# A change to a kernel

A Trainium2 kernel in Tile for eight cores. Each change is traced through the code before it is run; then its result is given, and at the end why.

## The inputs

From the reference program:

~~~python
kernel_name = 'mk_hybrid_d1_jaxref_r8_9868c2'
~~~

The reference program's inputs, by name, type and shape, before any split over the cores:

~~~text
L0_attn_a_x: bfloat16 [2, 1024, 128]
L0_attn_a_W_query: bfloat16 [128, 128]
L0_attn_a_W_key: bfloat16 [128, 128]
L0_attn_a_W_value: bfloat16 [128, 128]
L0_attn_a_W_proj: bfloat16 [128, 128]
L0_attn_a_b_proj: bfloat16 [128]
L0_attn_b_in_proj_w: bfloat16 [384, 128]
L0_attn_b_in_proj_b: bfloat16 [384]
L0_attn_b_out_w: bfloat16 [128, 128]
L0_attn_b_out_b: bfloat16 [128]
L0_ffn_Wr: bfloat16 [8, 128]
L0_ffn_br: bfloat16 [8]
L0_ffn_Wl1: bfloat16 [8, 128, 512]
L0_ffn_bl1: bfloat16 [8, 512]
L0_ffn_Wl2: bfloat16 [8, 256, 128]
L0_ffn_bl2: bfloat16 [8, 128]
L0_ffn_biases_N: bfloat16 [8]
~~~

## The kernel

This version passes the check below. Parts that the changes do not touch are left out, as marked.

~~~python
import numpy as np
import ml_dtypes
import concourse.bass as bass
import concourse.tile as tile
from concourse import mybir
from contextlib import ExitStack
from concourse.libnrt import (
    TRN2_NUM_CORES_PER_NODE,
    PhysicalAddress,
    get_dma_mask_from_physical,
    logical_to_physical_core_id,
)
from concourse.kernels.custom_comms.operand import DstId, remote_transfer
F32 = mybir.dt.float32
BF16 = mybir.dt.bfloat16
F16 = mybir.dt.float16
AF = mybir.ActivationFunctionType
ALU = mybir.AluOpType
AX = mybir.AxisListType
BIG = -1.0e30
P = 128
COMBOS = (
# ... lines 23 to 28 left out
def input_shard_spec():
    return {"L0_attn_a_x": ("core_a", None, None)}
def _bf(a):
    return np.asarray(a, dtype=np.float32).astype(ml_dtypes.bfloat16)
# ... lines 33 to 112 left out
def kernel(tc, ins, outs):
    with ExitStack() as st:
        _body(st, tc, ins, outs)
def _body(st, tc, ins, outs):
# ... lines 117 to 127 left out
    pp = st.enter_context(tc.psum_pool(name="pp", bufs=1))
    uid = [0]
    tiles = {}
    slow = [False]
    def T(shape, dt, name):
        if name not in tiles:
            tiles[name] = sb.tile(shape, dt, name=name)
        return tiles[name]
    def ptile(bank, n, dt):
        uid[0] += 1
        return pp.tile([P, n * (512 if dt == F32 else 1024)], dt, tag="q%d" % uid[0], name="q%d" % uid[0], offset=2048 * bank)
    flip = [0]
    def PS():
        flip[0] ^= 1
        return ptile(2 * (1 - flip[0]), 2, F32)
    BANK = {"k": 4, "v": 5, "a0": 6, "a1": 7}
    def PB(tag, dt=F32):
        return ptile(BANK.get(tag, tag), 1, dt)
    nc.scalar.preload_act_table_set("natural_log_exp_and_others")
# ... lines 147 to 206 left out
    every = nc.dram_tensor("every", [2, 1024, 128], BF16)
# ... lines 208 to 211 left out
    identf = cf[:, 0:128]
    def qsel(g, e):
        o = 256 + 128 * (2 * g + e)
        return cst[:, o:o + 128]
# ... lines 216 to 231 left out
    for e in range(2):
        nc.gpsimd.tensor_copy(wqp[:, :, e, :, 8 * e:8 * e + 8], wq_v[:, :, :, e])
    def ln_mv(xt, n, name, mid=None):
        stats = T([P, n, 6], F32, name + "_st")
        mv = T([P, n, 2], F32, name + "_mv")
        ve = T([P, n], F32, name + "_ve")
        for i in range(n):
            nc.vector.bn_stats(stats[:, i], xt[:, i])
        if mid:
            mid()
        for i in range(n):
            nc.vector.bn_aggr(mv[:, i], stats[:, i])
        nc.vector.tensor_scalar(ve[:], mv[:, :, 1], 1e-5, None, ALU.add)
        return mv, ve
    def ln_rstd(ve, n, name):
        rstd = T([P, n], F32, name + "_rs")
        nc.gpsimd.tensor_tensor(rstd[:], ve[:], nhalf[:, 0:n], ALU.pow)
        return rstd
    def ln_stats_act(xt, name):
        mv, ve = ln_mv(xt, 2, name)
        rstd = T([P, 2], F32, name + "_rs")
        nc.scalar.activation(rstd[:], ve[:], AF.Ln)
        nc.scalar.activation(rstd[:], rstd[:], AF.Exp, scale=-0.5)
        return mv, rstd
    def ln_stats(xt, n, name):
        mv, ve = ln_mv(xt, n, name)
        return mv, ln_rstd(ve, n, name)
    def norm(eng, o, i, mv, rstd, k):
        eng.tensor_scalar(o, i, mv[:, k, 0:1], rstd[:, k:k + 1], ALU.subtract, ALU.mult)
# ... lines 261 to 264 left out
    kT = T([P, 2, 1024], F16, "kT")
    def mm(o, l, r, start):
        nc.tensor.matmul(o, lhsT=l, rhs=r, start=start, stop=True, skip_group_check=True)
    def xflat(k):
        return xT[:, k:k + 2].rearrange("p k q -> p (k q)")
    def wk_g(g):
        return wkp[:, g].rearrange("p r c -> p (r c)")
    def aug_k(ps, col):
        for g in range(2):
            mm(ps[:, 256 * g:256 * g + 256], ksel, rows[:, col:col + 256], g == 0)
    def ln_norm(src, k, mv, rstd, eng=None):
        for i in range(2):
            norm(eng or nc.vector, xh[:, k + i], src[:, i], mv, rstd, i)
    def tview(pv):
        return pv[:, 256:384].bitcast(F16)
    def tpos(pv, k):
        for i in range(2):
            nc.tensor.transpose(tview(pv)[:, 128 * i:128 * i + 128], xh[:, k + i], idh[:])
    def tevac(pv, k):
        nc.vector.tensor_copy(xflat(k), tview(pv))
    def k_mm(ps, k):
        for g in range(2):
            mm(ps[:, 256 * g:256 * g + 256], wk_g(g), xflat(k), False)
    def v_mm(pv, k):
        for i in range(2):
            mm(pv[:, 128 * i:128 * i + 128], xT[:, k + i], wv[:], True)
    def v_view(pv, lo=0, hi=P):
        return pv[lo:hi, 0:256].rearrange("p (k h d) -> p k h d", k=2, h=16)
    def kv_evac(ps, pv, c):
        nc.vector.tensor_copy(kT[:, :, 256 * c:256 * c + 256], ps[:].rearrange("p (g q) -> p g q", g=2))
        nc.vector.tensor_copy(va[:, 2 * c:2 * c + 2, :, 0:8], v_view(pv))
    def xmc(c):
        return xm[:, 2 * c:2 * c + 2]
    isq8 = float(1.0 / np.sqrt(8.0))
    def diag_mask():
        ps = PS()
        for a in range(2):
            nc.tensor.matmul(ps[:, 512 * a:512 * a + 512].rearrange("p (n c) -> p n c", n=4), lhsT=ident,
                             rhs=msk[:].unsqueeze(1).broadcast_to([P, 4, 128]), start=True, stop=False, skip_group_check=True)
        return ps
    def diag_s(pts, t, ps):
        pv = ps[:].rearrange("p (a g e s q) -> p a g e s q", a=2, g=2, e=2, s=2)
        for a in range(2):
            r = 2 * t + a
            for s in range(4):
                par, p = s % 2, s // 2
                for g in range(2):
                    nc.tensor.matmul(pv[64 * par:64 * par + 64, a, g, :, p], lhsT=kO[32 * r:32 * r + 32, g, 64 * s:64 * s + 64],
                                     rhs=qT[32 * r:32 * r + 32, g, :, 64 * s:64 * s + 64], start=False, stop=True,
                                     tile_position=(32 * r, 64 * par), skip_group_check=True)
        pt = wk.tile([P, 2, 2, 2, 2, 64], BF16, tag="pt%d" % t, name="ptd")
        nc.scalar.activation(pt[:].rearrange("p a g e s q -> p (a g e s q)"), ps[:], AF.Exp, scale=isq8)
# ... lines 317 to 319 left out
    def q_aug():
        psq = [PB(2), PB(3)]
        for g in range(2):
            for e in range(2):
                mm(psq[g][:, 256 * e:256 * e + 256], qsel(g, e), rows[:, 1280:1536], e == 0)
        return psq
    def q_mm(psq):
        for g in range(2):
            for e in range(2):
                mm(psq[g][:, 256 * e:256 * e + 256], wqp[:, g, e].rearrange("p r c -> p (r c)"), xflat(8), False)
    gps = PB("a1")
    for i in range(9):
        mm(gps[:], zz[:, 0:128], zz[:], True)
    for i in range(2):
        mm(gps[:, 128 * i:128 * i + 128], wqkv[:, i], wqkv[:, i], True)
    psq = q_aug()
    pk, pv = PB("k"), PB("v")
    aug_k(pk, 1024)
    k0 = PB("a0")
    aug_k(k0, 0)
    gsb = T([P, 2, 128], BF16, "gsb")
# ... lines 341 to 346 left out
    def bound():
        nc.vector.tensor_tensor(gsb[:], gps[:, 0:256].rearrange("p (i c) -> p i c", i=2), blk[:, 0:1].broadcast_to([P, 2, 128]), ALU.mult)
        mm(gps[:, 256:384], gsb[:, 0], gsb[:, 1], True)
        junkf = T([P, 128], BF16, "junkf")
        with nc.allow_low_precision(reason="bound"):
            nc.scalar.activation(junkf[:], gps[:, 256:384], AF.Square, accum_out=ssq[:])
        ln_norm(xo16, 8, mvo, rso)
    mv0, ve0 = ln_mv(xmc(0), 2, "ln0", bound)
    rs0 = ln_rstd(ve0, 2, "ln0")
    tpos(pv, 8)
    for g in range(2):
        mm(gps[:, 384 + g:385 + g], blk[:, 1 + g], ssq[:], True)
    tevac(pv, 8)
    nc.vector.tensor_scalar(safe[:, 0:2], gps[:, 384:386], 49.0, None, ALU.is_le)
    v0 = PB("a1")
    mk0 = diag_mask()
    for i in range(2):
        mm(v0[:], zz[:, 0:128], zz[:], True)
    mv1, rs1 = ln_stats(xmc(1), 2, "ln1")
    ln_norm(xmc(1), 2, mv1, rs1, nc.gpsimd)
    q_mm(psq)
    ln_norm(xmc(0), 0, mv0, rs0)
    nc.scalar.activation(qT[:, 0].rearrange("p e q -> p (e q)"), psq[0][:, 0:512], AF.Copy, scale=safe[:, 0:1])
    k_mm(pk, 8)
    nc.vector.tensor_scalar(qT[:, 1].rearrange("p e q -> p (e q)"), psq[1][:, 0:512], safe[:, 1:2], None, ALU.mult)
    nc.scalar.copy(kO[:].rearrange("p g q -> p (g q)"), pk[:])
    tpos(v0, 0)
    tevac(v0, 0)
    mv2, rs2 = ln_stats(xmc(2), 2, "ln2")
    ln_norm(xmc(2), 4, mv2, rs2, nc.gpsimd)
    def attn_pair(u, g, fill=()):
        pts = []
        for t in range(2):
            ps = PS()
            pv = ps[:].rearrange("p (a e q) -> p a e q", a=2, e=2)
            for a in range(2):
                r = 2 * t + a
                for kb, c0, s0, s1 in COMBOS[u]:
                    w = 64 * (s1 - s0)
                    nc.tensor.matmul(pv[:, a, :, c0:c0 + w], lhsT=kT[32 * r:32 * r + 32, g, 128 * kb:128 * kb + 128],
                                     rhs=qT[32 * r:32 * r + 32, g, :, 64 * s0:64 * s1], start=True, stop=True,
                                     tile_position=(32 * r, 0))
            pt = wk.tile([P, 2, 2, 256], BF16, tag="pt%d" % t, name="pt")
            nc.scalar.activation(pt[:].rearrange("p a e q -> p (a e q)"), ps[:], AF.Exp, scale=isq8)
            pts.append(pt)
            if fill:
                fill[t]()
        return pts
    def pv_pair(u, g, pts):
        for t in range(2):
            for kb, c0, s0, s1 in COMBOS[u]:
                w = 64 * (s1 - s0)
                for a in range(2):
                    for e in range(2):
                        jj = 2 * a + e
                        h = 8 * g + 4 * t + jj
                        nc.tensor.matmul(acc[g][32 * jj:32 * jj + 9, t, 64 * s0:64 * s1], lhsT=va[:, kb, h, 0:9],
                                         rhs=pts[t][:, a, e, c0:c0 + w], start=False, stop=False,
                                         tile_position=(0, 32 * jj), skip_group_check=True)
    def diag_pv(pts, ts=(0, 1)):
        for t in ts:
            for g in range(2):
                for s in range(4):
                    par, p = s % 2, s // 2
                    for a in range(2):
                        for e in range(2):
                            jj = 2 * a + e
                            h = 8 * g + 4 * t + jj
                            nc.tensor.matmul(acc[g][32 * jj:32 * jj + 9, t, 64 * s:64 * s + 64], lhsT=vo[:, par, p, h, 0:9],
                                             rhs=pts[t][:, a, g, e, p], start=False, stop=False,
                                             tile_position=(0, 32 * jj), skip_group_check=True)
    acc = []
    def zero_acc():
        a_ = [PB("a0"), PB("a1")]
        for b in range(2):
            mm(a_[b][:], zz[:, 0:128], zz[:], True)
        acc[:] = [t_[:].rearrange("p (t q) -> p t q", t=2) for t_ in a_]
    def keep(t_, n):
        for i in range(n):
            mm(t_[:], zz[:, 0:128], zz[:], True)
    dpt = []
    diag_s(dpt, 0, mk0)
    k_mm(k0, 0)
    nc.vector.tensor_copy(kT[:, :, 0:256], k0[:].rearrange("p (g q) -> p g q", g=2))
    diag_s(dpt, 1, diag_mask())
    v_mm(pv, 8)
    keep(pk, 1)
    ch = {}
    def fill_a(c):
        def f():
            ch[c] = (PB("k"), PB("v"))
            k_, v_ = ch[c]
            keep(k_, 1)
            aug_k(k_, 256 * c)
            tpos(v_, 2 * c)
            tevac(v_, 2 * c)
        return f
    def fill_b(c):
        def f():
            k_, v_ = ch[c]
            k_mm(k_, 2 * c)
            v_mm(v_, 2 * c)
            kv_evac(k_, v_, c)
        return f
    def fill_v():
        v_mm(v0, 0)
        keep(pk, 2)
        for par in range(2):
            nc.vector.tensor_copy(vo[64 * par:64 * par + 64, par, :, :, 0:8], v_view(pv, 64 * par, 64 * par + 64))
        nc.vector.tensor_copy(va[:, 0:2, :, 0:8], v_view(v0))
    def fill_z():
        zero_acc()
        diag_pv(dpt, (0,))
    p00 = attn_pair(0, 0, (fill_v, fill_a(1)))
    mv3, rs3 = ln_stats(xmc(3), 2, "ln3")
    ln_norm(xmc(3), 6, mv3, rs3, nc.gpsimd)
    p01 = attn_pair(0, 1, (fill_b(1), lambda: keep(v0, 2)))
    p10 = attn_pair(1, 0, (fill_a(2), fill_b(2)))
    def pv_(u, g, p):
        return lambda: pv_pair(u, g, p)
    p11 = attn_pair(1, 1, (fill_z, lambda: diag_pv(dpt, (1,))))
    bl2 = T([8, 128], F16, "bl2")
    nc.vector.tensor_scalar(bl2[:], bl2b[:], 0.5, None, ALU.mult)
    wr2 = T([8, 2, 128], F32, "wr2")
    wrl = T([8, 1], F32, "wrl")
    nc.vector.tensor_copy(wrl[:], wr8[:, 127:128])
    for k in range(2):
        nc.vector.tensor_scalar(wr2[:, k], wr8[:], wrl[:], None, ALU.subtract)
    nc.vector.tensor_copy(wr2[:, 0, 127:128], brr[:, 0:1])
    nc.vector.tensor_tensor(wr2[:, 1, 127:128], brr[:, 0:1], brr[:, 1:2], ALU.add)
# ... lines 477 to 479 left out
    bsq = T([P, 2, 129], F32, "bsq")
    nc.gpsimd.tensor_tensor(bsq[:, :, 0:128], wi[:, 0:2], wi[:, 0:2], ALU.mult)
    nc.gpsimd.tensor_tensor(bsq[:, :, 128], bi16[:, 0:2], bi16[:, 0:2], ALU.mult)
    for k in range(1, 3):
        nc.vector.tensor_scalar(wih[:, k], wi[:, k], wil[:, k:k + 1], None, ALU.subtract)
    nc.vector.tensor_copy(wih[:, 1:3, 127], bi16[:, 1:3])
    bss = T([P, 2], BF16, "bss")
    with nc.allow_low_precision(reason="bound"):
        nc.vector.tensor_reduce(bss[:], bsq[:], AX.X, ALU.add)
    nc.vector.tensor_scalar(wih[:, 3], wo[:], 2.0, None, ALU.mult)
    cb = T([P, 128], F32, "cb")
    nc.vector.tensor_scalar(cb[:], bo[:], 2.0, None, ALU.mult)
    idq = T([P, 128], F16, "idq")
    nc.vector.tensor_scalar(idq[:], idh[:], 0.5, None, ALU.mult)
    bad1 = T([P, 1], F32, "bad1")
    nc.vector.memset(bad1[:], 1.0)
    xo = T([P, 2, 128], F32, "xo")
    for k in range(2):
        nc.gpsimd.tensor_tensor(xo[:, k], xo16[:, k], bproj[:], ALU.add)
    wproj = T([P, 128], F16, "wproj")
    nc.gpsimd.tensor_copy(wproj[:], wproj16[:])
    xf1 = T([P, 2, 128], F32, "xf1")
    xf2 = T([P, 2, 128], F32, "xf2")
    xh3 = T([P, 2, 128], F16, "xh3")
    vb = T([P, 2, 8, 17], BF16, "vb")
    for t_ in (xf1, xf2, xh3):
        nc.gpsimd.memset(t_[:, :, 127:128], 1.0)
    nc.gpsimd.memset(vb[:, :, :, 16:17], 1.0)
    def q_wih():
        if slow[0]:
            nc.vector.tensor_scalar(wih[:, 0], wi[:, 0], wil[:, 0:1], None, ALU.subtract)
            nc.vector.tensor_copy(wih[:, 0, 127:128], bi16[:, 0:1])
        else:
            nc.vector.tensor_scalar(wih[:, 0], wi[:, 0], wil[:, 0:1], safe[:, 2:3], ALU.subtract, ALU.mult)
            nc.vector.tensor_tensor(wih[:, 0, 127:128], bi16[:, 0:1], safe[:, 2:3], ALU.mult)
    wrT = T([P, 16], F32, "wrT")
    bpr = T([P, 2], F32, "bpr")
    def wr_t():
        ps = PB("k")
        for k in range(2):
            nc.tensor.transpose(ps[:, 8 * k:8 * k + 8], wr2[:, k], identf[0:8, 0:8])
        mm(ps[:, 16:18], blk[:, 3], bss[:], True)
        nc.vector.tensor_copy(wrT[:], ps[:, 0:16])
        nc.vector.tensor_copy(bpr[:], ps[:, 16:18])
        nc.vector.tensor_scalar(safe[:, 2:3], bpr[:, 0:1], bpr[:, 1:2], 5.2, ALU.mult, ALU.is_le)
        q_wih()
    wiT = T([P, 4, 128], F16, "wiT")
    wq3 = T([P, 2, 128], F16, "wq3")
    nc.vector.memset(wq3[:], 0.0)
    def wi_t(n):
        ps = PB("v", F16)
        for k in range(n):
            nc.tensor.transpose(ps[:, 128 * k:128 * k + 128], wih[:, k], idh[:])
        nc.vector.tensor_copy(wiT[:, 0:n].rearrange("p k c -> p (k c)"), ps[:, 0:128 * n])
        for e in range(2):
            nc.vector.tensor_copy(wq3[:, e].rearrange("p (r e c) -> p r e c", r=4, e=2)[:, :, e],
                                  wiT[:, 0].rearrange("p (r e c) -> p r e c", r=4, e=2)[:, :, e])
    p40 = attn_pair(4, 0, (fill_a(3), pv_(0, 0, p00)))
    p41 = attn_pair(4, 1, (fill_b(3), pv_(0, 1, p01)))
    w1 = T([P, 8, 512], F16, "w1")
    for i in range(4):
        nc.vector.tensor_tensor(w1[:, 2 * i:2 * i + 2], w1b[:, 2 * i:2 * i + 2], w1r[:, 2 * i:2 * i + 2], ALU.subtract)
    p20 = attn_pair(2, 0, (pv_(1, 0, p10), pv_(1, 1, p11)))
    wr_t()
    p21 = attn_pair(2, 1, (pv_(4, 0, p40), pv_(4, 1, p41)))
    wi_t(4)
    p30 = attn_pair(3, 0, (pv_(2, 0, p20), pv_(2, 1, p21)))
    p31 = attn_pair(3, 1, (pv_(3, 0, p30), lambda: None))
    jbank = [None]
    def junk(bank):
        if not slow[0]:
            jbank[0] = PB(bank)
    def warm(n):
        for i in range(0 if slow[0] else n):
            mm(jbank[0][:, 0:512], zz[:, 0:128], zz[:], True)
    ctxT = T([P, 4, 256], BF16, "ctxT")
    rl = T([P, 2, 2, 8], F32, "rl")
    cn = T([P, 2, 128], F16, "cn")
    def sel(g, bank):
        ps = PB(bank)
        for qt in range(2):
            for f in range(2):
                o = 72 * qt + 36 * f
                nc.tensor.matmul(ps[:, o:o + 36], lhsT=ctxT[:, 2 * g + f, 128 * qt:128 * qt + 128], rhs=selt, start=True, stop=True)
        cv = ps[:, 0:144].rearrange("p (k h d) -> p k h d", k=2, d=9)
        nc.vector.reciprocal(rl[:, g], cv[:, :, :, 8])
        nc.vector.tensor_tensor(cn[:, :, 64 * g:64 * g + 64].rearrange("p k (h d) -> p k h d", d=8), cv[:, :, :, 0:8],
                                rl[:, g].unsqueeze(3).broadcast_to([P, 2, 8, 8]), ALU.mult)
    def tposed(src, name, bank, eng=None):
        ps = PB(bank, F16)
        for k in range(2):
            nc.tensor.transpose(ps[:, 128 * k:128 * k + 128], src[:, k], idh[:])
        o = T([P, 256], F16, name)
        (eng or nc.vector.tensor_copy)(o[:], ps[:, 0:256])
        return o
    x2 = T([P, 2, 128], F32, "x2")
    ps2 = [None]
    def resid(ps, res):
        for k in range(2):
            mm(ps[:, 128 * k:128 * k + 128], identf, res[:, k], k == 0)
    def tail(acc, between):
        junk(0)
        nc.vector.tensor_copy(ctxT[:, 0:2], acc[0])
        between()
        nc.scalar.copy(ctxT[:, 2:4], acc[1])
        warm(1)
        sel(0, "k")
        warm(1)
        sel(1, "v")
        ps2[0] = PB(2)
        resid(ps2[0], xo)
        cnT = tposed(cn, "cnT", "k")
        warm(1)
        for k in range(2):
            mm(ps2[0][:, 128 * k:128 * k + 128], cnT[:, 128 * k:128 * k + 128], wproj[:], False)
        warm(7)
    tail(acc, pv_(3, 1, p31))
    def ln_late(xin, name):
        stats = T([P, 2, 6], F32, name + "_st")
        mv = T([P, 2, 2], F32, name + "_mv")
        ve = T([P, 2], F32, name + "_ve")
        rstd = T([P, 2], F32, name + "_rs")
        for k in range(2):
            nc.vector.bn_stats(stats[:, k], xin[:, 128 * k:128 * k + 128])
        for k in range(2):
            nc.vector.bn_aggr(mv[:, k], stats[:, k])
        nc.vector.tensor_scalar(ve[:], mv[:, :, 1], 1e-5, None, ALU.add)
        nc.scalar.activation(rstd[:], ve[:], AF.Ln)
        nc.scalar.activation(rstd[:], rstd[:], AF.Exp, scale=-0.5)
        return mv, rstd
    def ffn(xin, res, xf, nm, last):
        nc.scalar.copy(res[:].rearrange("p k d -> p (k d)"), xin[:, 0:256])
        mv, rstd = ln_late(xin, nm)
        if last and not slow[0]:
            nc.vector.tensor_copy(flag[:], pfl[0][0:1, 0:1])
        nc.scalar.preload_act_table_set("silu_and_others")
        for k in range(2):
            norm(nc.vector, xf[:, k, 0:127], xin[:, 128 * k:128 * k + 127], mv, rstd, k)
        xfT = T([P, 256], F32, nm + "xfT")
        xbT = T([P, 256], F16, nm + "xbT")
        tps = [PB("k"), PB("v")]
        for k in range(2):
            nc.tensor.transpose(tps[k][:, 0:128], xf[:, k], identf)
        yo = PB(7)
        resid(yo, res)
        for k in range(2):
            nc.vector.tensor_copy(xbT[:, 128 * k:128 * k + 128], tps[k][:, 0:128])
            nc.scalar.copy(xfT[:, 128 * k:128 * k + 128], tps[k][:, 0:128])
        sa = T([P, 8, 512], F32, nm + "sa")
        gt = T([P, 8, 2, 256], F16, nm + "gt")
        ysb = T([P, 4, 2, 2, 128], F16, nm + "ysb")
        ew = T([P, 2, 8], F16, nm + "ew")
        dg = T([P, 2, 8, 128], F16, nm + "dg")
        bt = {}
        yt = {}
        def pe_a(e):
            ps = PB(e % 2)
            for m in range(2):
                nc.tensor.matmul(ps[:, 256 * m:256 * m + 256], lhsT=w1[:, e, 128 * m:128 * m + 128], rhs=xbT[:], start=True, stop=True)
            nc.scalar.activation(sa[:, e], ps[:], AF.Silu)
        def pe_b(e):
            bt[e] = PB(2 + e % 2)
            for m in range(2):
                nc.tensor.matmul(bt[e][:, 256 * m:256 * m + 256], lhsT=w1[:, e, 256 + 128 * m:384 + 128 * m], rhs=xbT[:], start=True, stop=True)
        def dve_g(e):
            nc.vector.tensor_tensor(gt[:, e].rearrange("p m q -> p (m q)"), bt[e][:], sa[:, e], ALU.mult)
        def pe_y(e):
            if e >= 6:
                yt[e] = PB(e - 6)
            elif e % 2 == 0:
                yt[e // 2] = PB(4 + e // 2)
            for k in range(2):
                c = 128 * k + (256 * (e % 2) if e < 6 else 0)
                o = (yt[e] if e >= 6 else yt[e // 2])[:, c:c + 128]
                for m in range(2):
                    nc.tensor.matmul(o, lhsT=gt[:, e, m, 128 * k:128 * k + 128], rhs=w2[:, e, m], start=(m == 0), stop=(m == 1), skip_group_check=True)
        def y_evac(i):
            nc.scalar.copy(ysb[:, i].rearrange("p e k d -> p (e k d)"), yt[i][:])
        pe_a(0)
        pe_b(0)
        pe_a(1)
        rt = PB("a0")
        for k in range(2):
            nc.tensor.matmul(rt[:, 16 * k:16 * k + 16], lhsT=xfT[:, 128 * k:128 * k + 128], rhs=wrT[:], start=True, stop=True)
        pe_b(1)
        dve_g(0)
# ... lines 666 to 668 left out
        pe_y(0)
        m8 = T([P, 2, 8], F32, nm + "m8")
        mk = T([P, 2, 8], F32, nm + "mk")
        ms = T([P, 2, 8], F32, nm + "ms")
        sm = T([P, 2], F32, nm + "sm")
        dd = T([P, 2, 8], F32, nm + "dd")
        sc = T([P, 2, 2, 8], F32, nm + "sc")
        nc.vector.tensor_copy(sc[:], rt[:, 0:32].rearrange("p (k b e) -> p k b e", k=2, b=2))
        dve_g(1)
        for k in range(2):
            nc.vector.max(m8[:, k], sc[:, k, 1])
        for k in range(2):
            nc.vector.scalar_tensor_tensor(ms[:, k], sc[:, k, 1], m8[:, k, 1:2], sc[:, k, 0], ALU.is_ge, ALU.mult, accum_out=sm[:, k:k + 1])
        nc.vector.tensor_tensor(mk[:], sc[:, :, 1], m8[:, :, 1:2].broadcast_to([P, 2, 8]), ALU.is_ge)
        nc.vector.scalar_tensor_tensor(dd[:], sm[:].unsqueeze(2).broadcast_to([P, 2, 8]), -0.5, sc[:, :, 0], ALU.mult, ALU.add)
        nc.scalar.activation(dd[:], dd[:], AF.Tanh)
        pe_b(3)
        pe_y(1)
        pe_a(4)
        dve_g(2)
        nc.vector.scalar_tensor_tensor(ew[:], dd[:], 1.0, mk[:], ALU.add, ALU.mult)
        for k in range(2):
            nc.gpsimd.tensor_tensor(dg[:, k], idq[:].unsqueeze(1).broadcast_to([P, 8, 128]),
                                    ew[:, k].unsqueeze(2).broadcast_to([P, 8, 128]), ALU.mult)
        pe_b(4)
        pe_y(2)
        pe_a(5)
        te = rt[:, 128:256].bitcast(F16)
        for k in range(2):
            nc.tensor.transpose(te[0:8, 128 * k:128 * k + 128], ew[:, k], idh[:])
        ewT = T([8, 256], F16, nm + "ewT")
        dve_g(3)
        pe_b(5)
        pe_y(3)
        nc.scalar.copy(ewT[:], te[0:8, 0:256])
        pe_a(6)
        dve_g(4)
# ... lines 706 to 713 left out
        pe_y(5)
        def pe_d(e, ks=(0, 1)):
            for k in ks:
                mm(yo[:, 128 * k:128 * k + 128], dg[:, k, e], ysb[:, e // 2, e % 2, k], False)
        for k in range(2):
            mm(yo[:, 128 * k:128 * k + 128], ewT[:, 128 * k:128 * k + 128], bl2[:], False)
        pe_y(6)
        dve_g(7)
        y_evac(2)
        nc.vector.tensor_copy(ysb[:, 3, 0].rearrange("p k d -> p (k d)"), yt[6][:, 0:256])
        for e in range(4):
            pe_d(e)
        pe_y(7)
        nc.scalar.copy(ysb[:, 3, 1, 0], yt[7][:, 0:128])
        nc.vector.tensor_copy(ysb[:, 3, 1, 1], yt[7][:, 128:256])
        for e in range(4, 6):
            pe_d(e)
        for k in range(2):
            for e in (6, 7):
                pe_d(e, (k,))
        if not last:
            nc.scalar.preload_act_table_set("natural_log_exp_and_others")
        return yo
    x3 = T([P, 2, 128], F32, "x3")
    yps = [None]
    badA = T([P, 35], F32, "badA")
    clA = T([P, 32], F32, "clA")
    rlf = rl[:].rearrange("p g k h -> p (g k h)")
    def check(r, cl, bad):
        nc.vector.tensor_scalar(cl, r, 1.0e-37, 1.0e30, ALU.max, ALU.min)
        nc.vector.tensor_tensor(bad, cl, r, ALU.not_equal)
    def split_max(mx, hl, sc):
        nc.vector.tensor_scalar(hl(0), mx, -1.0 / sc, None, ALU.mult)
        nc.vector.scalar_tensor_tensor(mx, hl(0), sc, mx, ALU.mult, ALU.add)
        nc.vector.tensor_scalar(hl(1), mx, -1.0, None, ALU.mult)
    def max_a():
        psq = q_aug()
        q_mm(psq)
        for g in range(2):
            nc.vector.tensor_copy(qT[:, g].rearrange("p e q -> p (e q)"), psq[g][:, 0:512])
        lm = T([P, 2, 128], BF16, "lm")
        nc.vector.memset(lm[:], BIG)
        for p in range(2):
            for par in range(2):
                lo = 64 * par
                nc.vector.tensor_copy(lm[lo:lo + 64, p, lo:lo + 64], msk[lo:lo + 64, 64 * p:64 * p + 64])
        mx = T([P, 2, 16], F32, "mxa")
        mo = T([P, 2, 16], F32, "moa")
        hl = T([P, 2, 2, 16], F16, "hla")
        n = 0
        for g in range(2):
            for e in range(2):
                for r in range(4):
                    for qt in range(2):
# ... lines 768 to 770 left out
                        for c in range(2):
                            nc.tensor.matmul(ps[:, 512 * c:512 * c + 512], lhsT=lq, rhs=kT[32 * r:32 * r + 32, g, 512 * c:512 * c + 512],
                                             start=True, stop=True, tile_position=(32 * r, 0))
                        nc.tensor.matmul(ps[:, 1024:1152], lhsT=lm[:, qt], rhs=ident, start=True, stop=False, skip_group_check=True)
                        nc.tensor.matmul(ps[:, 1024:1152], lhsT=lq, rhs=kO[32 * r:32 * r + 32, g, 128 * qt:128 * qt + 128],
                                         start=False, stop=True, tile_position=(32 * r, 0), skip_group_check=True)
                        i = 4 * (2 * g + e) + r
                        for par in range(2):
                            sl = slice(64 * par, 64 * par + 64)
                            nc.vector.tensor_reduce(mx[sl, qt, i:i + 1], ps[sl, 0:256 * (2 * qt + par + 1)], AX.X, ALU.max)
                        nc.vector.tensor_reduce(mo[:, qt, i:i + 1], ps[:, 1024:1152], AX.X, ALU.max)
        nc.vector.tensor_tensor(mx[:], mx[:], mo[:], ALU.max)
        split_max(mx[:], lambda h: hl[:, :, h], 1024.0)
        selA = T([32, 4, 4, 32], F16, "selA")
        nc.vector.memset(selA[:], 0.0)
        for h in range(2):
            nc.vector.tensor_copy(selA[:, :, :, 25 + h], cst[0:32, 16 * h:16 * h + 16].rearrange("p (g r) -> p g r", g=4))
        ps = PB(6, F16)
        mt = T([32, 256], F16, "mta")
        for qt in range(2):
            nc.tensor.transpose(ps[0:32, 128 * qt:128 * qt + 128], hl[:, qt].rearrange("p h i -> p (h i)"), idh[:])
        nc.vector.tensor_copy(mt[:], ps[0:32, 0:256])
        for g in range(2):
            ps = PB(7)
            for e in range(2):
                nc.tensor.matmul(ps[:, 256 * e:256 * e + 256], lhsT=selA[:, 2 * g + e].rearrange("p r c -> p (r c)"), rhs=mt[:], start=True, stop=True)
            qv = qT[:, g].rearrange("p e q -> p (e q)")
            nc.vector.tensor_tensor(qv, qv, ps[:], ALU.add)
    def max_b(qb, kb_):
        mx = T([P, 4, 4], F32, "mxb")
        for r in range(4):
            ps = PB(r)
            for e in range(2):
                for s in range(4):
                    par, p = s % 2, s // 2
                    o = 128 * e + 64 * p
                    nc.tensor.matmul(ps[64 * par:64 * par + 64, o:o + 64], lhsT=qb[32 * r:32 * r + 32, e, 64 * s:64 * s + 64],
                                     rhs=kb_[32 * r:32 * r + 32, 64 * s:64 * s + 64], start=True, stop=True, tile_position=(32 * r, 64 * par))
            nc.vector.tensor_reduce(mx[:, r], ps[:, 0:256].rearrange("p (c k) -> p c k", c=4), AX.X, ALU.max)
        hl = T([P, 4, 32], BF16, "hlb")
        nc.vector.memset(hl[:], 0.0)
        split_max(mx[:], lambda h: hl[:, :, 4 * h:4 * h + 4], 1.0)
        ps = PB(4, BF16)
        mT = T([P, 128], BF16, "mTb")
        nc.tensor.transpose(ps[:, 0:128], hl[:].rearrange("p r c -> p (r c)"), ident)
        nc.vector.tensor_copy(mT[:], ps[:, 0:128])
        s4 = T([P, 4], F32, "s4b")
        selB = T([P, 4, 64], BF16, "selB")
        nc.vector.tensor_reduce(s4[:], cst[:, 0:128].rearrange("p (r w) -> p r w", w=32)[:, :, 0:8].rearrange("p r (h c) -> p c r h", h=2), AX.XY, ALU.add)
        nc.vector.tensor_copy(selB[:], s4[:].unsqueeze(2).broadcast_to([P, 4, 64]))
        return mT, selB
    ps4 = [None]
    pfl = [None]
    x4 = T([P, 2, 128], F32, "x4")
    x3c = T([P, 2, 128], F32, "x3c")
    def attn_b():
        mv, rstd = ln_late(yps[0], "lnb")
        if not slow[0]:
            check(rlf, clA[:], badA[:, 0:32])
        for k in range(2):
            norm(nc.vector, xh3[:, k, 0:127], yps[0][:, 128 * k:128 * k + 127], mv, rstd, k)
        nc.scalar.copy(x3[:].rearrange("p k d -> p (k d)"), yps[0][:, 0:256])
        for k in range(2):
            nc.gpsimd.tensor_tensor(x3c[:, k], x3[:, k], cb[:], ALU.add)
        x3T = tposed(xh3, "x3T", "k")
        warm(1)
        pq, pk, pv = PB("v"), PB("a0"), PB("a1")
        for e in range(2):
            mm(pq[:, 256 * e:256 * e + 256], wq3[:, e], x3T[:], e == 0)
        mm(pk[:, 0:256], wiT[:, 1], x3T[:], True)
        for k in range(2):
            mm(pv[:, 128 * k:128 * k + 128], x3T[:, 128 * k:128 * k + 128], wiT[:, 2], True)
        warm(2)
        qb = T([P, 2, 256], F16, "qb")
        nc.scalar.copy(qb[:].rearrange("p e q -> p (e q)"), pq[:])
        kb_ = T([P, 256], F16, "kb_")
        nc.vector.tensor_copy(kb_[:], pk[:, 0:256])
        nc.vector.tensor_copy(vb[:, :, :, 0:16], pv[:, 0:256].rearrange("p (k h d) -> p k h d", k=2, h=8))
        if slow[0]:
            mT, selB = max_b(qb, kb_)
        pb = []
        for t in range(2):
            ps = PS()
            pw = ps[:].rearrange("p (a c) -> p a c", a=2)[:, :, 0:256].rearrange("p a (e s q) -> p a e s q", e=2, s=2)
            for s in range(4):
                for a in range(2):
                    r = 2 * t + a
                    par, p = s % 2, s // 2
                    nc.tensor.matmul(pw[64 * par:64 * par + 64, a, :, p], lhsT=kb_[32 * r:32 * r + 32, 64 * s:64 * s + 64],
                                     rhs=qb[32 * r:32 * r + 32, :, 64 * s:64 * s + 64], start=True, stop=True,
                                     tile_position=(32 * r, 64 * par))
                    if slow[0]:
                        for e in range(2):
                            nc.tensor.matmul(pw[64 * par:64 * par + 64, a, e, p], lhsT=selB[32 * r:32 * r + 32, 2 * e + p],
                                             rhs=mT[32 * r:32 * r + 32, 64 * par:64 * par + 64], start=False, stop=True,
                                             tile_position=(32 * r, 64 * par), skip_group_check=True)
            pt = T([P, 2, 2, 2, 64], BF16, "pb%d" % t)
            nc.scalar.activation(pt[:].rearrange("p a e s q -> p a (e s q)"), ps[:].rearrange("p (a c) -> p a c", a=2)[:, :, 0:256], AF.Exp, scale=0.25)
            pb.append(pt)
        junk("v")
        warm(3)
        ovt = [PB("k"), PB("a1")]
        ov = [o_[:, 0:272].rearrange("p (k h d) -> p k h d", k=2, h=8) for o_ in ovt]
        for t in range(2):
            for a in range(2):
                for e in range(2):
                    h = 4 * t + 2 * a + e
                    for s in range(4):
                        par, p = s % 2, s // 2
                        lo = 64 * par
                        nc.tensor.matmul(ov[par][lo:lo + 64, p, h], lhsT=pb[t][lo:lo + 64, a, e, p], rhs=vb[lo:lo + 64, p, h],
                                         start=True, stop=True, tile_position=(lo, lo))
        warm(4)
        ps4[0] = PB(2)
        resid(ps4[0], x3c)
        rlb = T([P, 2, 8], F32, "rlb")
        cb16 = T([P, 2, 128], F16, "cb16")
        for par in range(2):
            sl = slice(64 * par, 64 * par + 64)
            nc.vector.reciprocal(rlb[sl], ov[par][sl, :, :, 16])
            nc.vector.tensor_tensor(cb16[sl].rearrange("p k (h d) -> p k h d", h=8), ov[par][sl, :, :, 0:16],
                                    rlb[sl].unsqueeze(3).broadcast_to([64, 2, 8, 16]), ALU.mult)
        cbT = tposed(cb16, "cbT", "a0")
        warm(1)
        if not slow[0]:
            bad = T([P, 1], F32, "bad")
            nc.vector.tensor_scalar(badA[:, 32:35], safe[:], 0.5, None, ALU.is_lt)
            nc.vector.tensor_reduce(bad[:], badA[:], AX.X, ALU.max)
        for k in range(2):
            mm(ps4[0][:, 128 * k:128 * k + 128], cbT[:, 128 * k:128 * k + 128], wiT[:, 3], False)
        if not slow[0]:
            pfl[0] = PB(7)
            nc.tensor.matmul(pfl[0][0:1, 0:1], lhsT=bad[:], rhs=bad1[:], start=True, stop=True)
        junk(0)
        warm(7)
    def rest():
        yps[0] = ffn(ps2[0], x2, xf1, "f1", False)
        junk(1)
        warm(7)
        attn_b()
    rest()
    col = st.enter_context(tc.collective(replica_groups=[list(range(8))], shared_outs=[every[:, :, :]], sems=1))
    flag = T([1, 1], mybir.dt.int32, "flag")
    mine = T([P, 2, 128], BF16, "mine")
    def final():
        y2 = ffn(ps4[0], x4, xf2, "f2", True)
        nc.scalar.copy(mine[:, 0], y2[:, 0:128])
        nc.vector.tensor_copy(mine[:, 1], y2[:, 128:256])
    final()
    fr = nc.values_load(flag[0:1, 0:1], min_val=0, max_val=1 << 20)
    with tc.If(fr != 0, preferred_fallthrough_block=False):
        slow[0] = True
        nc.scalar.preload_act_table_set("natural_log_exp_and_others")
        q_wih()
        wi_t(1)
        max_a()
        zero_acc()
        dpt = []
        for t in range(2):
            diag_s(dpt, t, diag_mask())
        diag_pv(dpt)
        for u in range(5):
            for g in range(2):
                pv_pair(u, g, attn_pair(u, g))
        tail(acc, lambda: None)
        rest()
        final()
    sched.close()
    NODE = TRN2_NUM_CORES_PER_NODE
    phys = [[logical_to_physical_core_id(lg, par, trn_type="TRN2") for lg in range(NODE)] for par in range(2)]
    ev = every[:, :, :].rearrange("b (p r) d -> b r p d", p=2)
    for arm in tc.SwitchCoreId([mybir.EngineType.Pool], n=2 * NODE):
        ph = phys[arm.node_id_4 & 1]
        rank = arm.logical % 8
        base = (arm.logical % NODE) - rank
        masks = [get_dma_mask_from_physical(ph[base + r], ph[base]) for r in range(8)]
        to = PhysicalAddress.from_phys(ph[base])
        b, c = rank // 4, rank % 4
        r0, r1 = 32 + 64 * c, 288 + 64 * c
        moves = [(mine[0:64], ev[b, r0:r0 + 64])]
        if c < 3:
            moves.append((mine[64:128], ev[b, r1:r1 + 64]))
        else:
            moves.append((mine[64:96], ev[b, r1:r1 + 32]))
            moves.append((mine[96:128, 0], every[b, r1 + 32:r1 + 64]))
            moves.append((mine[96:128, 1], every[b, 0:32]))
        pieces = [([s_], [bass.Dst(d_, rid=to.rid, pnc=to.pnc, write_sem=col.sems[0].sem)]) for s_, d_ in moves]
        col.remote_dma_fused([bass.RemoteDMATransfer(dma_engine_mask=masks[rank], pieces=pieces)])
        if rank == 0:
# ... lines 960 to 962 left out
~~~

## The check

Each version is built for the chip and then run in the instruction-level simulator with its race detector on. The run must end, and the outputs must be finite and agree with the reference within bounds. A version can fail by a data race, a semaphore race, a deadlock, NaN or inf, wrong values, a read of memory that it has not written, or a refusal by the build. The simulator fills memory that was never written with NaN and refuses most reads of bytes that still belong to an earlier tile. Tile gives a tile its slot at its first write; tiles of one tag take their slots in the order in which the code first writes them, while other ready work may be reordered; a deadlock over slots is found when the kernel is built.

## Change 1, to the kernel above

~~~diff
--- before.py
+++ after.py
@@ -544,7 +544,15 @@
     p21 = attn_pair(2, 1, (pv_(4, 0, p40), pv_(4, 1, p41)))
     wi_t(4)
     p30 = attn_pair(3, 0, (pv_(2, 0, p20), pv_(2, 1, p21)))
-    p31 = attn_pair(3, 1, (pv_(3, 0, p30), lambda: None))
+    ps2 = [None]
+    yps = [None]
+    def resid(ps, res):
+        for k in range(2):
+            mm(ps[:, 128 * k:128 * k + 128], identf, res[:, k], k == 0)
+    def fill_r():
+        ps2[0] = PB("v")
+        resid(ps2[0], xo)
+    p31 = attn_pair(3, 1, (pv_(3, 0, p30), fill_r))
     jbank = [None]
     def junk(bank):
         if not slow[0]:
@@ -572,11 +580,6 @@
         o = T([P, 256], F16, name)
         (eng or nc.vector.tensor_copy)(o[:], ps[:, 0:256])
         return o
-    x2 = T([P, 2, 128], F32, "x2")
-    ps2 = [None]
-    def resid(ps, res):
-        for k in range(2):
-            mm(ps[:, 128 * k:128 * k + 128], identf, res[:, k], k == 0)
     def tail(acc, between):
         junk(0)
         nc.vector.tensor_copy(ctxT[:, 0:2], acc[0])
@@ -585,14 +588,16 @@
         warm(1)
         sel(0, "k")
         warm(1)
-        sel(1, "v")
-        ps2[0] = PB(2)
-        resid(ps2[0], xo)
-        cnT = tposed(cn, "cnT", "k")
+        sel(1, 1)
+        cnT = tposed(cn, "cnT", 2)
         warm(1)
-        for k in range(2):
-            mm(ps2[0][:, 128 * k:128 * k + 128], cnT[:, 128 * k:128 * k + 128], wproj[:], False)
-        warm(7)
+        yps[0] = PB(7)
+        for i, t_ in enumerate((ps2[0], yps[0])):
+            if i:
+                resid(t_, xo)
+            for k in range(2):
+                mm(t_[:, 128 * k:128 * k + 128], cnT[:, 128 * k:128 * k + 128], wproj[:], False)
+        warm(4)
     tail(acc, pv_(3, 1, p31))
     def ln_late(xin, name):
         stats = T([P, 2, 6], F32, name + "_st")
@@ -607,8 +612,7 @@
         nc.scalar.activation(rstd[:], ve[:], AF.Ln)
         nc.scalar.activation(rstd[:], rstd[:], AF.Exp, scale=-0.5)
         return mv, rstd
-    def ffn(xin, res, xf, nm, last):
-        nc.scalar.copy(res[:].rearrange("p k d -> p (k d)"), xin[:, 0:256])
+    def ffn(xin, yo, xf, nm, last):
         mv, rstd = ln_late(xin, nm)
         if last and not slow[0]:
             nc.vector.tensor_copy(flag[:], pfl[0][0:1, 0:1])
@@ -617,11 +621,10 @@
             norm(nc.vector, xf[:, k, 0:127], xin[:, 128 * k:128 * k + 127], mv, rstd, k)
         xfT = T([P, 256], F32, nm + "xfT")
         xbT = T([P, 256], F16, nm + "xbT")
-        tps = [PB("k"), PB("v")]
+        tps = [PB(4), PB(3)]
         for k in range(2):
             nc.tensor.transpose(tps[k][:, 0:128], xf[:, k], identf)
-        yo = PB(7)
-        resid(yo, res)
+        warm(1)
         for k in range(2):
             nc.vector.tensor_copy(xbT[:, 128 * k:128 * k + 128], tps[k][:, 0:128])
             nc.scalar.copy(xfT[:, 128 * k:128 * k + 128], tps[k][:, 0:128])
@@ -735,7 +738,6 @@
             nc.scalar.preload_act_table_set("natural_log_exp_and_others")
         return yo
     x3 = T([P, 2, 128], F32, "x3")
-    yps = [None]
     badA = T([P, 35], F32, "badA")
     clA = T([P, 32], F32, "clA")
     rlf = rl[:].rearrange("p g k h -> p (g k h)")
@@ -821,7 +823,6 @@
         return mT, selB
     ps4 = [None]
     pfl = [None]
-    x4 = T([P, 2, 128], F32, "x4")
     x3c = T([P, 2, 128], F32, "x3c")
     def attn_b():
         mv, rstd = ln_late(yps[0], "lnb")
@@ -829,23 +830,23 @@
             check(rlf, clA[:], badA[:, 0:32])
         for k in range(2):
             norm(nc.vector, xh3[:, k, 0:127], yps[0][:, 128 * k:128 * k + 127], mv, rstd, k)
-        nc.scalar.copy(x3[:].rearrange("p k d -> p (k d)"), yps[0][:, 0:256])
-        for k in range(2):
-            nc.gpsimd.tensor_tensor(x3c[:, k], x3[:, k], cb[:], ALU.add)
         x3T = tposed(xh3, "x3T", "k")
         warm(1)
-        pq, pk, pv = PB("v"), PB("a0"), PB("a1")
+        pq, pk, pv = [PB(5), PB(4)], PB(6), PB(3)
+        qb = T([P, 2, 256], F16, "qb")
+        kb_ = T([P, 256], F16, "kb_")
         for e in range(2):
-            mm(pq[:, 256 * e:256 * e + 256], wq3[:, e], x3T[:], e == 0)
+            mm(pq[e][:, 0:256], wq3[:, e], x3T[:], True)
         mm(pk[:, 0:256], wiT[:, 1], x3T[:], True)
         for k in range(2):
             mm(pv[:, 128 * k:128 * k + 128], x3T[:, 128 * k:128 * k + 128], wiT[:, 2], True)
-        warm(2)
-        qb = T([P, 2, 256], F16, "qb")
-        nc.scalar.copy(qb[:].rearrange("p e q -> p (e q)"), pq[:])
-        kb_ = T([P, 256], F16, "kb_")
-        nc.vector.tensor_copy(kb_[:], pk[:, 0:256])
+        nc.scalar.copy(qb[:, 0], pq[0][:, 0:256])
+        nc.vector.tensor_copy(qb[:, 1], pq[1][:, 0:256])
+        nc.scalar.copy(kb_[:], pk[:, 0:256])
         nc.vector.tensor_copy(vb[:, :, :, 0:16], pv[:, 0:256].rearrange("p (k h d) -> p k h d", k=2, h=8))
+        nc.scalar.copy(x3[:].rearrange("p k d -> p (k d)"), yps[0][:, 0:256])
+        for k in range(2):
+            nc.gpsimd.tensor_tensor(x3c[:, k], x3[:, k], cb[:], ALU.add)
         if slow[0]:
             mT, selB = max_b(qb, kb_)
         pb = []
@@ -867,45 +868,49 @@
             pt = T([P, 2, 2, 2, 64], BF16, "pb%d" % t)
             nc.scalar.activation(pt[:].rearrange("p a e s q -> p a (e s q)"), ps[:].rearrange("p (a c) -> p a c", a=2)[:, :, 0:256], AF.Exp, scale=0.25)
             pb.append(pt)
-        junk("v")
-        warm(3)
-        ovt = [PB("k"), PB("a1")]
-        ov = [o_[:, 0:272].rearrange("p (k h d) -> p k h d", k=2, h=8) for o_ in ovt]
+        ovb = ((4, 5), (0, 1))
+        ovt = [[PB(c) for c in ovb[0]], None]
+        rlb = T([P, 2, 8], F32, "rlb")
+        cb16 = T([P, 2, 128], F16, "cb16")
         for t in range(2):
-            for a in range(2):
-                for e in range(2):
-                    h = 4 * t + 2 * a + e
-                    for s in range(4):
-                        par, p = s % 2, s // 2
-                        lo = 64 * par
-                        nc.tensor.matmul(ov[par][lo:lo + 64, p, h], lhsT=pb[t][lo:lo + 64, a, e, p], rhs=vb[lo:lo + 64, p, h],
-                                         start=True, stop=True, tile_position=(lo, lo))
-        warm(4)
+            if t:
+                ovt[1] = [PB(c) for c in ovb[1]]
+            ov = [o_[:, 0:136].rearrange("p (k h d) -> p k h d", k=2, h=4) for o_ in ovt[t]]
+            for par in range(2):
+                lo = 64 * par
+                for p in range(2):
+                    for a in range(2):
+                        for e in range(2):
+                            h = 2 * a + e
+                            nc.tensor.matmul(ov[par][lo:lo + 64, p, h], lhsT=pb[t][lo:lo + 64, a, e, p], rhs=vb[lo:lo + 64, p, 4 * t + h],
+                                             start=True, stop=True, tile_position=(lo, lo))
+            for par in range(2):
+                sl = slice(64 * par, 64 * par + 64)
+                hs = slice(4 * t, 4 * t + 4)
+                nc.vector.reciprocal(rlb[sl, :, hs], ov[par][sl, :, :, 16])
+                nc.vector.tensor_tensor(cb16[sl, :, 64 * t:64 * t + 64].rearrange("p k (h d) -> p k h d", h=4), ov[par][sl, :, :, 0:16],
+                                        rlb[sl, :, hs].unsqueeze(3).broadcast_to([64, 2, 4, 16]), ALU.mult)
         ps4[0] = PB(2)
         resid(ps4[0], x3c)
-        rlb = T([P, 2, 8], F32, "rlb")
-        cb16 = T([P, 2, 128], F16, "cb16")
-        for par in range(2):
-            sl = slice(64 * par, 64 * par + 64)
-            nc.vector.reciprocal(rlb[sl], ov[par][sl, :, :, 16])
-            nc.vector.tensor_tensor(cb16[sl].rearrange("p k (h d) -> p k h d", h=8), ov[par][sl, :, :, 0:16],
-                                    rlb[sl].unsqueeze(3).broadcast_to([64, 2, 8, 16]), ALU.mult)
-        cbT = tposed(cb16, "cbT", "a0")
+        yps[0] = PB(7)
+        resid(yps[0], x3c)
+        cbT = tposed(cb16, "cbT", 6)
+        junk(0)
         warm(1)
         if not slow[0]:
             bad = T([P, 1], F32, "bad")
             nc.vector.tensor_scalar(badA[:, 32:35], safe[:], 0.5, None, ALU.is_lt)
             nc.vector.tensor_reduce(bad[:], badA[:], AX.X, ALU.max)
-        for k in range(2):
-            mm(ps4[0][:, 128 * k:128 * k + 128], cbT[:, 128 * k:128 * k + 128], wiT[:, 3], False)
+        for t_ in (ps4[0], yps[0]):
+            for k in range(2):
+                mm(t_[:, 128 * k:128 * k + 128], cbT[:, 128 * k:128 * k + 128], wiT[:, 3], False)
         if not slow[0]:
-            pfl[0] = PB(7)
+            pfl[0] = PB(3)
             nc.tensor.matmul(pfl[0][0:1, 0:1], lhsT=bad[:], rhs=bad1[:], start=True, stop=True)
-        junk(0)
         warm(7)
     def rest():
-        yps[0] = ffn(ps2[0], x2, xf1, "f1", False)
-        junk(1)
+        yps[0] = ffn(ps2[0], yps[0], xf1, "f1", False)
+        junk(2)
         warm(7)
         attn_b()
     rest()
@@ -913,7 +918,7 @@
     flag = T([1, 1], mybir.dt.int32, "flag")
     mine = T([P, 2, 128], BF16, "mine")
     def final():
-        y2 = ffn(ps4[0], x4, xf2, "f2", True)
+        y2 = ffn(ps4[0], yps[0], xf2, "f2", True)
         nc.scalar.copy(mine[:, 0], y2[:, 0:128])
         nc.vector.tensor_copy(mine[:, 1], y2[:, 128:256])
     final()
@@ -932,6 +937,7 @@
         for u in range(5):
             for g in range(2):
                 pv_pair(u, g, attn_pair(u, g))
+        fill_r()
         tail(acc, lambda: None)
         rest()
         final()
~~~

### Trace

1. The hunks, in order.
 - p31: `ps2`, `yps` and `resid` move up. `fill_r` opens `PB("v")` (bank 5) and adds `xo`.
 - `x2` and the old `resid` go.
 - `tail`: `sel(1, 1)` goes to bank 1, `cnT` to bank 2, a second sum `yps[0] = PB(7)` is added, and `warm(4)` replaces `warm(7)`.
 - `ffn`: takes `yo` as an argument; `res` and its copy go; `tps` are banks 4 and 3; one `warm(1)` is added.
 - The later `yps = [None]` and `x4` go.
 - `attn_b`, first half: `pq` becomes banks 5 and 4, `pk` 6, `pv` 3; the x3 copy moves later.
 - `attn_b`, second half: `ov` is split per t, in banks (4,5) and (0,1); `ps4` in bank 2, a copy `yps[0]` in bank 7, `cbT` in 6, `pfl` in 3, `junk(0)` earlier.
 - `rest` uses `junk(2)`; `final` passes `yps[0]`; the slow branch calls `fill_r()`.

2. Names. `ps2`, `yps`, `resid` and `fill_r` stand before p31; `xo` and `identf` are older. `def ffn(xin, yo, xf, nm, last)` matches both calls: `ffn(ps2[0], yps[0], xf1, "f1", False)` and `ffn(ps4[0], yps[0], xf2, "f2", True)`. In the printed lines nothing still uses `x2`, `x4` or `res` as a tile inside `ffn`. Lines 666-668 and 706-713 are left out and are not guessed at.

3. Bank 5 around `fill_r`. The latest earlier bank-5 tiles are `fill_b(3)`'s `v_`, read by `kv_evac`, and `wi_t(4)`'s tile, read into `wiT`. Both have their last accessor before `fill_r` in the code. After it, the printed code takes no bank 5 until `pe_y(2)` with `PB(4 + 1)`. `PS()` takes banks 0-3 and `acc` takes 6 and 7. So `ps2` lives from p31 to the `norm` calls in `ffn`, which precede `pe_y(2)`. No cycle.

4. Accumulation bits in banks 5 and 7. `resid` does k=0 with start True, which clears the whole bank's bits, then k=1 with start False, which overwrites columns 128:256. The Trainium skill's PSUM page states that a later start=False matmul then adds. Does another start=True fall in the bank before the `wproj` sum? Bank 5: none by step 3. Bank 7: `resid(t_, xo)` and the two `mm(..., False)` are consecutive on that tile.

5. Bank 7 in `tail`. `acc[1]` is bank 7. It is written last by `between()` = `pv_pair(3, 1)` and read by `nc.scalar.copy(ctxT[:, 2:4], acc[1])`, both before `yps[0] = PB(7)`. Its last reader precedes the new tile's first write in the code, and `sel(1, 1)` needs that copy anyway. Closed.

6. Other banks of `tail`. `junk(0)` takes bank 0, `sel(0)` 4, `sel(1)` 1, `cnT` 2. The p31 score tiles in (0,1) and (2,3) end with their Exp reads, which `pv_pair(3, 1)` needs before `acc` is complete. The junk tile is kept through `warm(4)` and the new `warm(1)` in `ffn`; `pe_a(0)` with `PB(0)` comes after that. No use follows a successor on the bank.

7. `ffn`, first call. xin is bank 5, yo bank 7. `tps` in 4 and 3: bank 4 held `sel(0)`, read; bank 3 held scores, read. `pe_a` uses 0/1, `pe_b` 2/3, `rt` 6, `yt` 4, 5, 6, then 0 and 1. Nothing printed opens bank 7, so yo keeps its bits until `pe_d`. Value: yo was identity times a copy of xin; now it is the same sum `xo + cn·wproj` formed afresh in fp32. Equal within rounding.

8. `rest` and `attn_b`, first half. `junk(2)`: bank 2's last owner is an even `bt`, consumed by `dve_g`. `x3T` uses bank 4 after `yt[0]`. `pq[1]` reuses bank 4, but its matmul reads `x3T`, which is the evacuation of the old tile. `pk` in 6 follows `yt[2]`, read by `y_evac(2)`; `pv` in 3 follows `bt[7]`, read by `dve_g(7)`; `pq[0]` in 5 follows `yt[1]`, whose evacuation `pe_d(2)` and `pe_d(3)` need. With one bank per e, start True on both halves loses nothing. The `qb` halves and `kb_` are fully written before the scores and before `max_b`.

9. Is the junk tile of bank 2 used after `PS()` takes (2,3)? The only uses are `warm(7)` and the one `warm(1)`; `warm(2)` is removed, and the next warm follows `junk(0)`. Closed.

10. The `ov` loops. For t=0 the banks are 4 (par 0) and 5 (par 1); `0:136` is 2·4·17. First trip: partitions 0:64, p=0, h=0, vb head 0. Middle: t=0, par=1, p=1, h=3, partitions 64:128, head 3. Last: t=1, par=1, p=1, h=3, head 7, bank 1. The Trainium skill's PSUM page warns of different row tiles in one bank: rows 0 and 64 go to separate banks each time. Every element is a single product with stop=True, so clearing bits between them harms nothing.

11. Evacuation shapes: `ov[...][:, :, :, 16]` is [64,2,4], as is `rlb[sl, :, hs]`; `cb16` columns 64t:64t+64 split as h=4, d=16. The union over t and par covers all of `cb16`. One PSUM input per VectorE instruction, so legal.

12. Can `ovt[1]` in (0,1) meet a score tile not yet read? The two `PS()` tiles cover (0,1) and (2,3) in either order; both end with the Exp that makes `pb[0]` and `pb[1]`. t=1 matmuls need `pb[1]`, and `pb[0]` needs only earlier work. No circular wait.

13. End of `attn_b`. The old `yps[0]` in bank 7 is last read by the x3 copy, and `x3c` derives from it, so `resid(yps[0], x3c)` follows that read. `cbT` in 6 follows `pk`, read into `kb_`. `junk(0)` follows bank 0's `ov` reads. `pfl` moved to 3, so its start=True no longer touches yo's bank 7.

14. `pfl` against `tps` in the second `ffn`: `flag` is copied from `pfl[0]` before `PB(3)` is first written by a transpose. In slow mode both the write and the read are skipped. The second xin is bank 2, read by `norm` before `pe_b(0)` opens bank 2.

15. Slow branch. `final` has read y2 in bank 7 before `max_a` takes `PB(7)`. `fill_r()` opens bank 5 after `wi_t(1)` was evacuated and before `tail` needs `ps2[0]`. `max_b` uses 0-4: `pv` (3) and `pq[1]` (4) are evacuated earlier. The score lines of `max_a` are partly left out and unchanged.

16. Cross-engine reads of one bank (`xbT` on VectorE, `xfT` on ScalarE; x3 copy beside `norm`) lie within one tile, where order is inserted between engines. Removed blocks carry no hand-written waits.

17. Weighing. No fault was met. The riskiest new access is the long-lived sum in bank 7 used as `yo`; it is closed by `pfl[0] = PB(3)` and by `acc[1]` being copied to `ctxT` first. Next is `ps2` in bank 5, closed by `norm` preceding `pe_y(2)`. The forecast is a pass, with a remainder for scheduler choices over overlapping offsets.

Verdict before the run: it passes the check (chance of passing: 86 in 100).

### Result

The version passed the check.

## Why change 1 passed

A near version deadlocked:

~~~text
concourse.bass_interp.DeadlockException: Deadlock detected!
Tile q77_1071 (needed by I-1072, InstMatmult from kernel.py::860) is waiting for a slot of tag 'q77' (without tag= or offset=, a tile's tag is its name) of pool 'pp' (bufs=1); live tiles on the bytes of that tag's free slots: q70_1013.
If tiles on the same bytes must be live at the same time, give one of them other bytes, for example with offset= or a larger ring window.
Core 0, ins I-1073, InstMatmult from kernel.py::860 deadlocked waiting for instruction I-1072, InstMatmult from kernel.py::860 to start in instruction I-1073
[cut]
~~~

From that version to this one:

~~~diff
--- before.py
+++ after.py
@@ -896,4 +896,5 @@
         resid(yps[0], x3c)
         cbT = tposed(cb16, "cbT", 6)
+        junk(0)
         warm(1)
         if not slow[0]:
@@ -907,5 +908,4 @@
             pfl[0] = PB(3)
             nc.tensor.matmul(pfl[0][0:1, 0:1], lhsT=bad[:], rhs=bad1[:], start=True, stop=True)
-        junk(0)
         warm(7)
     def rest():
~~~

The junk tile of bank 2 could most easily have broken. `junk(2)` in `rest` opens it; its uses are the `warm(7)` after it and the `warm(1)` after `x3T`. Then the second `PS()` of `attn_b` takes banks 2 and 3, and `ps4[0] = PB(2)` follows. What keeps this right is `junk(0)` before the `warm(1)` that follows `cbT`: that call then writes a fresh bank 0 tile, so the bank 2 tile is finished before the scores.

The near version had `junk(0)` only after `pfl`, so that `warm(1)` still wrote the `junk(2)` tile. Counting `PB` and `PS` calls from q70 as that tile gives `x3T` q71, `pq` q72 and q73, `pk` q74, `pv` q75, and the score tiles q76 and q77. The message fits: q77 waits while q70 is live on its bytes. q70 could be released only after a `warm(1)` that stands behind q77's matmuls in the code. I-1073 waits for I-1072 to start.

The rule comes from the message: with `bufs=1`, a tile on the same bytes must be released before the next is first written. The build found the cycle, so no program reached a chip.

The trace in hindsight. The forecast was right. Step 9 decided it: it lists the uses of the bank 2 junk tile and closes on "the next warm follows `junk(0)`", exactly the order the near version lacked. Step 17 ranked bank 7 and `ps2` as riskiest and left this place out, though step 9 had closed it. The pass settles, for the simulator, the doubt of step 17 over tiles sharing bytes at overlapping offsets. Steps 7 and 15 partly border on left-out lines of `ffn` and `max_a`. The values that the left-out lines of `ffn` give were covered only by the run.

To carry over. When a change moves a helper tile that is held in a shared variable, such as `jbank[0]`, to another PSUM bank, list every later call that still writes through the variable and check that it is reassigned before the first such call after another tile takes that bank.
